# A change to a kernel

A Trainium2 kernel in Tile for eight cores. Each change is traced through the code before it is run; then its result is given, and at the end why.

## The inputs

From the reference program:

~~~python
kernel_name = 'mk_adj_preln_d2_adj_r2_bf4812'
~~~

The reference program's inputs, by name, type and shape, before any split over the cores:

~~~text
x: bfloat16 [8192, 128]
adj: bfloat16 [8192, 8192]
L0_gnn_h: bfloat16 [8192, 128]
L1_gnn_W_msg: bfloat16 [128, 128]
L1_gnn_b_msg: bfloat16 [128]
L1_gnn_W_ih: bfloat16 [384, 128]
L1_gnn_W_hh: bfloat16 [384, 128]
L1_gnn_b_ih: bfloat16 [384]
L1_gnn_b_hh: bfloat16 [384]
~~~

## The kernel

This version passes the check below.

~~~python
from concourse import mybir
import concourse.bass as bass
BF = mybir.dt.bfloat16
F32 = mybir.dt.float32
ACT = mybir.ActivationFunctionType
ALU = mybir.AluOpType
ENG = mybir.EngineType
CORES = ("core_a", "core_b", "hbm")
def input_shard_spec():
    return {"adj": (CORES, None), "x": (CORES, None), "L0_gnn_h": (CORES, None)}
def kernel(tc, ins, outs):
    nc = tc.nc
    adj, x, h = ins["adj"], ins["x"], ins["L0_gnn_h"]
    out = outs[0]
    def rows(ap):
        return ap.rearrange("(p t) f -> p (t f)", t=8)
    adj_v = adj.rearrange("(m b e) (R q k) -> b R e q m k", m=128, b=4, e=2, R=8, q=4)
    out_v = out.rearrange("(R p t) f -> p R (t f)", R=8, p=128, t=8)
    with (
        tc.sbuf_pool(name="big", bufs=1) as big,
        tc.sbuf_pool(name="land", bufs=7) as land,
        tc.sbuf_pool(name="const", bufs=1) as cp,
        tc.sbuf_pool(name="work", bufs=2) as wp,
        tc.sbuf_pool(name="gates", bufs=1) as gp,
        tc.psum_pool(name="psl1", bufs=1) as psl1,
        tc.psum_pool(name="psl0", bufs=2) as psl0,
        tc.psum_pool(name="psg", bufs=1) as psg,
        tc.psum_pool(name="pst", bufs=2) as pst,
    ):
        T = [big.tile([128, 32, 256], F32, name=f"T{b}") for b in range(4)]
        H0 = [big.tile([128, 8, 256], BF, name=f"H0_{k}") for k in range(4)]
        M1 = [big.tile([128, 8, 128], BF, name=f"M1_{t}") for t in range(8)]
        PIECES = [(0, slice(0, 128)), (1, slice(0, 128)), (2, slice(0, 128)), (3, slice(0, 64)), (3, slice(64, 128))]
        Y = [H0[b] for b in range(4)]
        xo = cp.tile([128, 8, 128], BF, name="xo")
        x_rows = rows(x)
        for k in range(2):
            nc.sync.dma_start(
                out=xo[:, 4 * k : 4 * k + 4, :].rearrange("p t f -> p (t f)"), in_=x_rows[:, 512 * k : 512 * k + 512]
            )
        ho = cp.tile([128, 8, 128], BF, name="ho")
        h0 = cp.tile([128, 8, 128], BF, name="h0")
        eps = cp.tile([128, 1], F32, name="eps")
        warm = cp.tile([128, 1], F32, name="warm")
        def stats(src, n, tag):
            st = wp.tile([128, n, 6], F32, name=f"st{tag}")
            mv = wp.tile([128, n, 2], F32, name=f"mv{tag}")
            for t in range(n):
                nc.vector.bn_stats(out=st[:, t, :], in_=src[:, t, :])
            for t in range(n):
                nc.vector.bn_aggr(out=mv[:, t, :], in_=st[:, t, :])
            return mv
        with (
            tc.collective(
                replica_groups=[list(range(8))], shared_outs=[t[:] for t in H0 + M1], sems=17
            ) as cc,
            tc.manual_schedule(engines={ENG.PE, ENG.DVE, ENG.Activation, ENG.Pool}),
        ):
            def gather(k, dst, src):
                n = cc.remote_dma_broadcast_einops(dst, src, remote_sem=cc.sems[k], repeat="R p c -> S p R c")
                cc.wait_inc(cc.sems[k], n, acquire=[dst])
            def load(k):
                t, R = divmod(k, 8)
                b, e = divmod(t, 2)
                A = land.tile([128, 4, 256], BF, name="A")
                nc.sync.dma_start(out=A[:], in_=adj_v[b, R, e])
                nc.vector.transpose(
                    out=T[b][:, 4 * R : 4 * R + 4, 128 * e : 128 * e + 128].rearrange("p c (r s) -> p s c r", s=4),
                    in_=A[:].rearrange("p s k -> p (s k)").bitcast(F32).rearrange("p (s r c) -> p s c r", s=4, c=4),
                )
            nc.vector.memset(eps[:], 1e-5)
            nc.vector.memset(warm[:], 1.0)
            nc.scalar.activation(warm[:], warm[:], ACT.Sqrt)
            def ln0_stats(k):
                mv = stats(xo[:, 2 * k : 2 * k + 2, :], 2, f"a{k}")
                sd = wp.tile([128, 2], F32, name=f"sd{k}")
                nc.scalar.activation(sd[:], mv[:, :, 1], ACT.Sqrt, bias=eps[:])
                return mv, sd
            def ln0_apply(k, mv, sd):
                rs = wp.tile([128, 2], F32, name=f"rs{k}")
                nc.vector.reciprocal(out=rs[:], in_=sd[:])
                hk = h0[:, 2 * k : 2 * k + 2, :]
                if k % 2 == 0:
                    for t in range(2):
                        nc.vector.tensor_scalar(
                            out=hk[:, t, :], in0=xo[:, 2 * k + t, :], scalar1=mv[:, t, 0:1], scalar2=rs[:, t : t + 1],
                            op0=ALU.subtract, op1=ALU.mult,
                        )
                    nc.vector.tensor_scalar_max(out=hk, in0=hk, scalar1=0.0)
                else:
                    nn = wp.tile([128, 2], F32, name=f"nn{k}")
                    nc.vector.scalar_tensor_tensor(
                        out=nn[:], in0=mv[:, :, 0], scalar=-1.0, in1=rs[:], op0=ALU.mult, op1=ALU.mult
                    )
                    for t in range(2):
                        nc.scalar.activation(
                            hk[:, t, :], xo[:, 2 * k + t, :], ACT.Relu, bias=nn[:, t : t + 1], scale=rs[:, t : t + 1]
                        )
                gather(k, H0[k][:], hk.rearrange("p t f -> p (t f)"))
            s0, s1 = ln0_stats(0), ln0_stats(1)
            ln0_apply(0, *s0)
            s2 = ln0_stats(2)
            ln0_apply(1, *s1)
            s3 = ln0_stats(3)
            ln0_apply(2, *s2)
            ln0_apply(3, *s3)
            nc.scalar.activation(warm[:], warm[:], ACT.Sigmoid)
            wn = cp.tile([128, 8, 128], BF, name="wn")
            wt = cp.tile([128, 8, 128], BF, name="wt")
            bias = cp.tile([128, 4], F32, name="bias")
            idf = cp.tile([128, 128], F32, name="idf")
            idb = cp.tile([128, 128], BF, name="idb")
            nc.gpsimd.memset(idf[:], 0.0)
            nc.gpsimd.affine_select(
                out=idf[:], in_=idf[:], compare_op=ALU.not_equal, fill=1.0, base=0,
                pattern=[[-1, 128]], channel_multiplier=1,
            )
            nc.gpsimd.memset(wn[:, 7, :], 0.0)
            def side_loads(k):
                if k == 5:
                    nc.sync.dma_start(out=wn[:, 0, :], in_=ins["L1_gnn_W_msg"][:, :])
                if k in (8, 32):
                    lo = 512 * (k // 32)
                    nc.sync.dma_start(
                        out=ho[:].rearrange("p t f -> p (t f)")[:, lo : lo + 512], in_=rows(h)[:, lo : lo + 512]
                    )
                if k == 46:
                    nc.sync.dma_start(out=wn[:, 1:4, :], in_=ins["L1_gnn_W_ih"].rearrange("(t p) f -> p t f", p=128))
                    nc.sync.dma_start(out=wn[:, 4:7, :], in_=ins["L1_gnn_W_hh"].rearrange("(t p) f -> p t f", p=128))
                    nc.sync.dma_start(out=wn[0:3, 7, :], in_=ins["L1_gnn_b_ih"].rearrange("(o p) -> o p", o=3))
                    nc.sync.dma_start(out=wn[3:6, 7, :], in_=ins["L1_gnn_b_hh"].rearrange("(o p) -> o p", o=3))
                    nc.sync.dma_start(out=wn[6:7, 7, :], in_=ins["L1_gnn_b_msg"].rearrange("(o p) -> o p", o=1))
            wmT = wt[:, 0, :]
            wihT = [wt[:, 1 + i, :] for i in range(3)]
            whhT = [wt[:, 4 + i, :] for i in range(3)]
            bcol = cp.tile([128, 7], F32, name="bcol")
            b_r, b_z = bias[:, 0:1], bias[:, 1:2]
            b_in, b_hn, b_msg = bcol[:, 2:3], bcol[:, 5:6], bcol[:, 6:7]
            def weight_transposes(ts):
                for t in ts:
                    tp = pst.tile([128, 512], F32, name="tp")
                    tpb = tp[:].bitcast(BF)[:, 0:128]
                    nc.tensor.transpose(tpb, wn[:, t, :], idb[:])
                    if t < 7:
                        nc.scalar.copy(out=wt[:, t, :], in_=tpb)
                    else:
                        nc.scalar.copy(out=bcol[:], in_=tpb[:, 0:7])
                if 7 in ts:
                    nc.gpsimd.tensor_add(out=bias[:, 0:2], in0=bcol[:, 0:2], in1=bcol[:, 3:5])
            base = cp.tile([128, 8, 128], F32, name="base")
            x1 = base
            h1 = cp.tile([128, 8, 128], BF, name="h1")
            h1T = cp.tile([128, 8, 128], BF, name="h1T")
            acc1t = [psl1.tile([128, 512], F32, name=f"acc1_{b}") for b in range(2)]
            acc1 = [acc1t[b % 2][:, (b // 2) * 256 : (b // 2) * 256 + 256] for b in range(4)]
            def adjT(b, R, c, e):
                return T[b][:, 4 * R + c, :].bitcast(BF).rearrange("p (i e)->p i e", e=2)[:, :, e]
            def l0_mm(t, R, acc, js):
                b, e = divmod(t, 2)
                for j in js:
                    nc.tensor.matmul(
                        acc[:, 0:128], lhsT=adjT(b, R, j // 2, j % 2)[:, e * 128 : e * 128 + 128],
                        rhs=H0[j // 2][:, R, (j % 2) * 128 : (j % 2) * 128 + 128],
                        start=(R == 0 and j == 0), stop=(R == 7 and j == 7), skip_group_check=True,
                    )
            mhalf = cp.tile([128, 1], F32, name="mhalf")
            nc.gpsimd.memset(mhalf[:], -0.5)
            def post(t, acc):
                xt = x1[:, t, :]
                nc.vector.scalar_tensor_tensor(
                    out=xt, in0=acc[:, 0:128], scalar=0.9, in1=xt, op0=ALU.mult, op1=ALU.add
                )
                mv = stats(x1[:, t : t + 1, :], 1, "b")
                ve = wp.tile([128, 1], F32, name="ve")
                nc.vector.tensor_scalar_add(out=ve[:], in0=mv[:, 0, 1:2], scalar1=1e-5)
                rp = wp.tile([128, 1], F32, name="rp")
                nc.gpsimd.tensor_tensor(out=rp[:], in0=ve[:], in1=mhalf[:], op=ALU.pow)
                nm = wp.tile([128, 1], F32, name="nm")
                nc.vector.tensor_scalar_mul(out=nm[:], in0=mv[:, 0, 0:1], scalar1=-1.0)
                nn = wp.tile([128, 1], F32, name="nn")
                nc.gpsimd.tensor_mul(out=nn[:], in0=nm[:], in1=rp[:])
                nc.scalar.activation(h1[:, t, :], xt, ACT.Relu, bias=nn[:], scale=rp[:])
            def m_tr(t):
                tp = pst.tile([128, 512], F32, name="tp")
                tpb = tp[:].bitcast(BF)[:, 0:128]
                nc.tensor.transpose(tpb, h1[:, t, :], idb[:])
                nc.scalar.copy(out=h1T[:, t, :], in_=tpb)
            def m_mm(t):
                mp = pst.tile([128, 512], F32, name="tp")
                nc.tensor.matmul(mp[:, 0:128], lhsT=h1T[:, t, :], rhs=wmT, start=True, stop=True)
                m = wp.tile([128, 128], BF, name="m")
                nc.scalar.copy(out=m[:], in_=mp[:, 0:128])
                gather(4 + t, M1[t][:], m[:])
            opened = set()
            def l1_mm(t, b, half, ps=slice(0, 128), last=False):
                c, e = divmod(t, 2)
                o = acc1[b].rearrange("f (e p) -> f e p", e=2)[:, :, ps]
                for R in range(4 * half, 4 * half + 4):
                    nc.tensor.matmul(
                        o, lhsT=M1[t][:, R, :], rhs=adjT(b, R, c, e).rearrange("k (e p) -> k e p", e=2)[:, :, ps],
                        start=(b % 2 not in opened), stop=(last and R == 4 * half + 3), skip_group_check=True,
                    )
                    opened.add(b % 2)
            def gru_pre(i):
                b, ps = PIECES[i]
                n = ps.stop - ps.start
                pool, names = (psg, ("ga", "gb")) if i % 2 == 0 else (psl0, ("acc0", "acc0"))
                ga, gb = [pool.tile([128, 512], F32, name=nm) for nm in names]
                hT = h1T[:, 2 * b : 2 * b + 2, ps]
                g = [
                    gt[:, o : o + 2 * n].rearrange("f (e p) -> f e p", e=2)
                    for gt, o in ((ga, 0), (ga, 2 * n), (gb, 0), (gb, 2 * n))
                ]
                nc.tensor.matmul(g[0], lhsT=whhT[0], rhs=hT, start=True, stop=False, skip_group_check=True)
                nc.tensor.matmul(g[1], lhsT=whhT[1], rhs=hT, start=False, stop=False, skip_group_check=True)
                nc.tensor.matmul(g[3], lhsT=whhT[2], rhs=hT, start=True, stop=True, skip_group_check=True)
                return g, hT
            def l1_msg(i):
                b, ps = PIECES[i]
                msg = wp.tile([128, 2, ps.stop - ps.start], BF, name=f"msg{ps.start}_{ps.stop}")
                nc.scalar.activation(
                    msg[:], acc1[b].rearrange("f (e p) -> f e p", e=2)[:, :, ps], ACT.Relu, bias=b_msg
                )
                return msg
            def l1_gates(i, g, hT, msg):
                b, ps = PIECES[i]
                for k in (0, 2, 1):
                    nc.tensor.matmul(g[k], lhsT=wihT[k], rhs=msg[:], start=False, stop=True, skip_group_check=True)
                r, z, zc, n2, nn = [
                    gp.tile([128, 2, 128], F32, name=nm)[:, :, ps] for nm in ("gr", "gz", "gzc", "gn2", "gnn")
                ]
                zh, p1 = zhp[i % 2]
                nc.scalar.activation(r, g[0], ACT.Sigmoid, bias=b_r)
                nc.vector.scalar_tensor_tensor(out=n2, in0=g[3], scalar=b_hn, in1=r, op0=ALU.add, op1=ALU.mult)
                nc.scalar.activation(z, g[1], ACT.Sigmoid, bias=b_z)
                nc.vector.tensor_add(out=n2, in0=n2, in1=g[2])
                nc.scalar.activation(nn, n2, ACT.Tanh, bias=b_in)
                nc.vector.tensor_scalar(out=zc, in0=z, scalar1=-1.0, scalar2=1.0, op0=ALU.mult, op1=ALU.add)
                nc.vector.tensor_mul(out=zh[:, :, ps], in0=z, in1=hT)
                nc.vector.tensor_mul(out=p1[:, :, ps], in0=nn, in1=zc)
                return zh, p1
            def l1_out(i, zh, p1):
                b, ps = PIECES[i]
                tp = pst.tile([128, 512], F32, name="tp")
                for k, s in enumerate((zh, p1)):
                    for e in range(2):
                        nc.tensor.matmul(
                            tp[:, e * 128 : e * 128 + 128], lhsT=s[:, e, :], rhs=idb[:],
                            start=(k == 0 and e == 0), stop=(k == 1), skip_group_check=True,
                        )
                yb = wp.tile([128, 2, 128], BF, name="yb")
                nc.vector.tensor_add(
                    out=yb[ps], in0=tp[ps, 0:256].rearrange("p (t f) -> p t f", t=2), in1=x1[ps, 2 * b : 2 * b + 2, :]
                )
                gather(12 + i, Y[b][ps], yb[ps].rearrange("p t f -> p (t f)"))
                nc.sync.dma_start(out=out_v[ps, :, 256 * b : 256 * b + 256], in_=Y[b][ps])
            zhp = [[cp.tile([128, 2, 128], BF, name=f"{nm}{k}") for nm in ("zh", "p1")] for k in range(2)]
            for pair in zhp:
                for z in pair:
                    nc.gpsimd.memset(z[:], 0.0)
            ahead = list(range(64))
            def load_to(k):
                while ahead and ahead[0] <= k:
                    side_loads(ahead[0])
                    load(ahead.pop(0))
            LEAD = [2, 2, 3, 3, 4, 4, 4, 4]
            UNIT = 0.53
            units = [(t, b, half) for b in range(4) for t in range(8) for half in range(2)]
            now, ready = 12.0, {}
            def arrive(k):
                return 23.2 + 0.8 * (k - 5) + (k >= 8) * 0.4 + (k >= 32) * 0.4 + (k >= 46) * 1.2 + 0.73 * max(0, k // 8 - 1)
            def fill_unit():
                for u in units:
                    t, b, half = u
                    if t < 7 and ready.get(t, 1e9) <= now and arrive(16 * b + 8 + 4 * half + 3) <= now:
                        units.remove(u)
                        l1_mm(*u)
                        return True
                return False
            load_to(2)
            nc.vector.tensor_copy(out=idb[:], in_=idf[:])
            load_to(4)
            accs, pending = {}, []
            def run_pending():
                nonlocal now
                for p in list(pending):
                    if p[0] <= now:
                        pending.remove(p)
                        p[1](*p[2:])
                        now += 0.07
            HEAD = 6
            for t in range(8):
                acc = psl0.tile([128, 512], F32, name="acc0")
                if t == 0:
                    load_to(HEAD)
                    for q in range(4):
                        for R in range(HEAD):
                            l0_mm(0, R, acc, (2 * q, 2 * q + 1))
                            now += 0.14
                    weight_transposes([0])
                    now = max(now, arrive(HEAD))
                for R in range(8):
                    if t == 0 and R < HEAD:
                        continue
                    k = 8 * t + R
                    load_to(k + LEAD[t])
                    while now < arrive(k):
                        run_pending()
                        if fill_unit():
                            now += UNIT
                        else:
                            now += 0.1
                    run_pending()
                    if k == 54:
                        weight_transposes(range(1, 8))
                    l0_mm(t, R, acc, range(8))
                    now += UNIT
                    if R == 6:
                        nc.vector.scalar_tensor_tensor(
                            out=base[:, t, :], in0=ho[:, t, :], scalar=0.1, in1=xo[:, t, :], op0=ALU.mult, op1=ALU.add
                        )
                post(t, acc)
                done = max(now, arrive(min(63, 8 * t + 7 + LEAD[t])) - 0.4)
                pending.append((done + 2.6, m_tr, t))
                pending.append((done + 3.2, m_mm, t))
                ready[t] = done + 8.5
            while now < ready[7]:
                run_pending()
                if fill_unit():
                    now += UNIT
                else:
                    now += 0.1
            print("left", len(units), now, ready)
            for p in pending:
                p[1](*p[2:])
            rest = [u for u in units if u[0] < 7]
            blocks = [[u for u in rest if u[1] == b] for b in range(3)]
            blocks += [[u + (PIECES[i][1],) for u in rest if u[1] == 3] for i in (3, 4)]
            now = 0.0
            msgs, pre, st, t_msg, t_gate, t_free = {}, {}, {}, {}, {}, [0.0, 0.0]
            n_last = n_gate = n_out = 0
            while n_out < 5:
                if n_out < n_gate and t_gate[n_out] <= now:
                    l1_out(n_out, *st[n_out])
                    n_out += 1
                    now += 0.3
                elif n_gate < n_last and n_gate - n_out < 2 and t_msg[n_gate] <= now and t_free[n_gate % 2] <= now:
                    i = n_gate
                    st[i] = l1_gates(i, *gru_pre(i), msgs[i])
                    now += 0.8 if i < 3 else 0.4
                    t_gate[i] = now + (3.2 if i < 3 else 2.4)
                    t_free[i % 2] = t_gate[i] - 0.6
                    n_gate += 1
                elif n_last < 5 and not blocks[n_last] and n_last - n_gate < 2:
                    i = n_last
                    b, ps = PIECES[i]
                    for half in range(2):
                        l1_mm(7, b, half, ps, half == 1)
                    now += 1.06 if i < 3 else 0.54
                    msgs[i] = l1_msg(i)
                    t_msg[i] = now + 0.6
                    n_last += 1
                else:
                    todo = [q for q in blocks if q]
                    if todo:
                        u = todo[0].pop(0)
                        l1_mm(*u)
                        now += 0.53 if len(u) == 3 else 0.27
                    else:
                        now += 0.1
~~~

## The check

Each version is built for the chip and then run in the instruction-level simulator with its race detector on. The run must end, and the outputs must be finite and agree with the reference within bounds. A version can fail by a data race, a semaphore race, a deadlock, NaN or inf, wrong values, a read of memory that it has not written, or a refusal by the build. The simulator fills memory that was never written with NaN and refuses most reads of bytes that still belong to an earlier tile. Tile gives a tile its slot at its first write; tiles of one tag take their slots in the order in which the code first writes them, while other ready work may be reordered; a deadlock over slots is found when the kernel is built.

## Change 1, to the kernel above

~~~diff
--- before.py
+++ after.py
@@ -54,7 +54,7 @@
             tc.collective(
                 replica_groups=[list(range(8))], shared_outs=[t[:] for t in H0 + M1], sems=17
             ) as cc,
-            tc.manual_schedule(engines={ENG.PE, ENG.DVE, ENG.Activation, ENG.Pool}),
+            tc.manual_schedule(engines={ENG.PE, ENG.DVE, ENG.Activation, ENG.Pool, ENG.SP}),
         ):
             def gather(k, dst, src):
                 n = cc.remote_dma_broadcast_einops(dst, src, remote_sem=cc.sems[k], repeat="R p c -> S p R c")
@@ -263,12 +263,13 @@
                 while ahead and ahead[0] <= k:
                     side_loads(ahead[0])
                     load(ahead.pop(0))
-            LEAD = [2, 2, 3, 3, 4, 4, 4, 4]
+            LEAD = [1, 2, 2, 3, 3, 3, 3, 3]
             UNIT = 0.53
             units = [(t, b, half) for b in range(4) for t in range(8) for half in range(2)]
             now, ready = 12.0, {}
             def arrive(k):
-                return 23.2 + 0.8 * (k - 5) + (k >= 8) * 0.4 + (k >= 32) * 0.4 + (k >= 46) * 1.2 + 0.73 * max(0, k // 8 - 1)
+                late = 0.4 * (k >= 8) + 0.4 * (k >= 32) + 1.2 * (k >= 46) + 0.73 * max(0, k // 8 - 1)
+                return 25.1 + 0.794 * (k - 7) + late
             def fill_unit():
                 for u in units:
                     t, b, half = u
@@ -315,15 +316,15 @@
                         weight_transposes(range(1, 8))
                     l0_mm(t, R, acc, range(8))
                     now += UNIT
-                    if R == 6:
+                    if R == 5 + (t == 0):
                         nc.vector.scalar_tensor_tensor(
                             out=base[:, t, :], in0=ho[:, t, :], scalar=0.1, in1=xo[:, t, :], op0=ALU.mult, op1=ALU.add
                         )
                 post(t, acc)
-                done = max(now, arrive(min(63, 8 * t + 7 + LEAD[t])) - 0.4)
-                pending.append((done + 2.6, m_tr, t))
-                pending.append((done + 3.2, m_mm, t))
-                ready[t] = done + 8.5
+                start = max(now + 0.15, arrive(min(63, 8 * t + 7 + LEAD[t])) - 0.17)
+                pending.append((start + 2.4, m_tr, t))
+                pending.append((start + 3.0, m_mm, t))
+                ready[t] = start + 8.2
             while now < ready[7]:
                 run_pending()
                 if fill_unit():
~~~

### Trace

1. The diff, hunk by hunk.
 - `tc.manual_schedule(engines={..., ENG.SP})` adds the queue that issues `nc.sync.dma_start`: `A` loads, side loads into `wn` and `ho`, and the `out_v` stores.
 - `LEAD` becomes `[1, 2, 2, 3, 3, 3, 3, 3]`, altering how far `load_to(k + LEAD[t])` runs ahead. It touches tag `A` (7 slots), `T`, `wn`, `ho`.
 - `arrive` gets a new origin and slope. It steers only the Python time model, and so the code order of matmul units and of the pending `m_tr` and `m_mm` calls.
 - `if R == 5 + (t == 0)` moves the `base` instruction, which reads `ho[:, t, :]` and `xo[:, t, :]`.
 - `done` becomes `start`, with new offsets for `m_tr`, `m_mm` and `ready[t]`.

2. SP in written order: can the five queues wait in a circle? Load k takes an `A` slot whose earlier holder is load k-7. Its reader is `nc.vector.transpose` of load k-7, written earlier in the code. A DVE instruction ahead of that transpose, such as `post(t)`, waits for matmuls also written earlier. The `out_v` store reads `Y[b][ps]`, whose gather comes on the line before. Every wait found here points backwards in the code, so holding SP to that order adds no circle among these lines. Which engine issues the gathers' remote DMAs is not shown.

3. `LEAD` against the L0 matmuls. `l0_mm(t, R, ...)` reads `T[b]` written by load 8b'+R of its own t, plus `H0`. The call `load_to(k + LEAD[t])` stands before it with LEAD at least 1, so load k is always written first. In the head, `load_to(HEAD)` issues loads up to 6, and the matmuls use R = 0..5. Closed by that call.

4. `LEAD` against the L1 units. `l1_mm(t, b, half)` reads whole rows of `T[b]`, so its last needed load is 16b + 8 + 4·half + 3. `fill_unit` demands `arrive(...) <= now`, and runs only inside `while now < arrive(k)`. Monotonicity of the new `arrive`: 0.794 per step, and every extra term grows with k. So an index admitted there lies below k, except for the drift of `run_pending`, 0.07 per item. Reaching k+1 would take 0.794, some eleven items, while two are added per t; and load k+1 would be written by then anyway. Example: b=0, half=0 needs load 11, and `arrive(11)` is 25.1 + 3.176 + 0.4 = 28.676; k must exceed 11 there. This order stands.

5. `ready` against the gather into `M1[t]`. The gather is in `m_mm`, pending at `start + 3.0`; `ready[t]` is `start + 8.2`. `run_pending` precedes each `fill_unit`, so the 5.2 gap puts the gather first. `m_tr` is earlier in the list with time 2.4, so it precedes `m_mm`. For t=7 the loop `while now < ready[7]` runs both before the `rest` units, and the leftover loop calls anything still pending. No unit reads an unwritten `M1`.

6. Side loads against their readers under smaller LEAD values. `wn[:, 0, :]` comes at `k == 5`, inside `load_to(HEAD)` = `load_to(6)`, before `weight_transposes([0])`. The rest of `wn` comes at 46; `weight_transposes(range(1, 8))` comes at k = 54, after `load_to(57)`. Both are in order.

7. `ho` remains. Its only writers are in `if k in (8, 32)`: at 8, `lo = 512 * (8 // 32) = 0`, which fills columns 0..511, tiles t = 0..3; at 32, `lo = 512`, tiles 4..7. The reader is the `base` instruction. Is 8 reached before the first read?
 - t = 0: the loop skips R = 0..5 because of `R < HEAD` with HEAD = 6. First trip is R = 6, k = 6. `load_to(6 + LEAD[0])` is `load_to(7)`. The list `ahead` held 7 onward, so only load 7 is popped; `side_loads(7)` does nothing.
 - Then `l0_mm(0, 6, ...)`, then the test: `5 + (t == 0)` is 6, equal to R. So `base[:, 0, :]` is computed from `ho[:, 0, :]` here.
 - R = 7, k = 7: `load_to(8)` calls `side_loads(8)`, the first write of `ho`, after the read.
 Before the change `LEAD[0]` was 2, so at R = 6 `load_to(8)` had already issued it. Now the read is written one trip ahead of the load.

8. Could something else have filled `ho` or turned the order round? `ho = cp.tile(...)` only declares it; there is no memset and no other DMA into it. Dependencies follow the traced order, so the later DMA becomes a write after a read, and cannot serve the earlier read. Moreover `ho` has no slot until its first write, and this read comes before it. `ho` is dense bf16 and its t=0 columns are unwritten at that point, on every core and every schedule.

9. The remaining `base` trips. t = 1: R = 5, k = 13, load 8 long issued. t = 4: R = 5, k = 37, `load_to(40)`, beyond 32. t = 7: R = 5, k = 61, fine. `post(t, acc)` reads `x1 = base` after R = 7, later than each write. Only t = 0 fails.

10. PSUM tags under the changed order. Each `acc0` is finished by its `post(t, acc)` within its own trip, two slots apart; `tp` tiles are written and read by adjacent lines. The order of the opening L1 matmul per bank is tracked by `opened` at code-writing time, and PE keeps that order. No fault here.

11. Weighing: the fault of step 7 is certain on every schedule, and comes early, in the first L0 tile. It is a read of `ho` before any write, so the forecast is a refused or NaN-filled read of unwritten memory. Less likely is that the build objects first to a tile with no slot at its read, or that the report comes as NaN in `base`.

Verdict before the run: it reads memory that it has not written, or goes out of bounds (chance of passing: 3 in 100).

### Result

The version read memory that it had not written, or went out of bounds.

~~~text
concourse.bass_interp.WorkerFailure: Worker process crashed during simulation: 1 (exit code 1), 2 (exit code 1), 3 (exit code 1), 5 (exit code 1), 7 (exit code 1), 8 (exit code 1)
Worker 1 raised RuntimeError: Attempt to read data for sbuf tensor ho_140 (id: 23) accessed memory that's uninitialized
(The other workers' errors are in this exception's `raised`, and on stderr.)
~~~

## Trying a fix

Step 7 found this fault: tensor `ho_140` in Worker 1's message is the tile `ho`, read by the `base` instruction at k = 6, before `side_loads(8)`. The repair must write the read after `load_to(8)`; moving it to R = 7 keeps the new `LEAD`. The other side loads already precede their readers.

~~~diff
--- before.py
+++ after.py
@@ -317,5 +317,5 @@
                     l0_mm(t, R, acc, range(8))
                     now += UNIT
-                    if R == 5 + (t == 0):
+                    if R == 5 + 2 * (t == 0):
                         nc.vector.scalar_tensor_tensor(
                             out=base[:, t, :], in0=ho[:, t, :], scalar=0.1, in1=xo[:, t, :], op0=ALU.mult, op1=ALU.add
~~~

For t = 0 the test now holds at R = 7, where `load_to(8)` has already written the DMA for tiles 0 to 3 of `ho`. `post(0, acc)` still comes after the loop, so `base` is written before its use. No tile or count is added. DVE waits for a DMA written earlier, which closes no circle. A second fault hidden by the first, perhaps from holding SP to written order, remains the main risk. Chance of passing: 90 in 100.

The patched version passed the check.

The run confirms the forecast: the read of `ho` no longer comes before its load, and no second fault showed; the patched version was not run on a chip. The patch cures the fault. It gives up the earlier place of `base[:, 0, :]` at R = 6, while tiles 1 to 7 keep R = 5. Setting `LEAD[0]` back to 2 would also put `load_to(8)` before the read, but would undo part of the change.

## Why change 1 failed

A dependency follows code order, so a read written before the DMA that fills its tile is never served by it; the later DMA is only ordered after the read. This is how Tile tracks dependencies, and the message agrees with it. Before the change `LEAD[0]` was 2, so `load_to(8)` ran already at k = 6, ahead of the same read.

On a chip (not run) the code itself orders no load before the read, so `base[:, 0, :]` would take leftover bytes and the first tile would be wrong.

The trace in hindsight. The forecast before the first run was right, and by the real cause. Steps 7 and 8 decided it, and both hold; the patched version, which moves only that read, passed.

Recounted: `arrive(11)` is 25.1 + 3.176 + 0.4 = 28.676, and the gap from 3.0 to 8.2 is 5.2; both hold. Two statements are too wide. Step 4 says that `fill_unit` runs only inside `while now < arrive(k)`, but the later loop `while now < ready[7]` calls it too. By then `load_to` has issued all 64 loads, so the step's conclusion stands. Step 10 says that each `acc0` is finished by its `post(t, acc)`; `gru_pre` also takes two tiles of that name for odd i, which `post` does not read. The patched version's pass shows no fault there.

Step 2 left open which engine issues the gathers. Step 8's "Dependencies follow the traced order" rested on Tile's behaviour, and the message agrees with it. The result settles step 11's doubt whether the build would object first: the error arose during simulation.

To carry over. When a prefetch lead is shortened, recompute for every reader of a side load the first trip at which its load has been issued, including trips that a head loop skips.
